# A change to a kernel

A Trainium2 kernel in raw Bass. Each change is traced through the code before it is run; then its result is given, and at the end why.

## The inputs

From the reference program:

~~~python
kernel_name = 'mk_sandwich_d2_jaxref_r8_c45b1c'
~~~

The reference program's inputs, by name, type and shape:

~~~text
L0_attn_X: float32 [2, 1024, 256]
L0_attn_Wq: float32 [256, 256]
L0_attn_bq: float32 [256]
L0_attn_Wk: float32 [256, 256]
L0_attn_bk: float32 [256]
L0_attn_Wv: float32 [256, 256]
L0_attn_bv: float32 [256]
L0_attn_Wo: float32 [256, 256]
L0_attn_bo: float32 [256]
L0_ffn_w_gate: int8 [256, 1024]
L0_ffn_w_up: int8 [256, 1024]
L0_ffn_w_down: int8 [1024, 256]
L0_ffn_s_gate: float32 [1024]
L0_ffn_s_up: float32 [1024]
L0_ffn_s_down: float32 [256]
L1_attn_W: float32 [256, 768]
L1_attn_b: float32 [768]
L1_ffn_w1: float32 [1024, 256]
L1_ffn_b1: float32 [1024]
L1_ffn_w2: float32 [256, 1024]
L1_ffn_b2: float32 [256]
~~~

## The kernel

This version passes the check below. Parts that the changes do not touch are left out, as marked.

~~~python
from contextlib import ExitStack
import numpy as np
from concourse import mybir
F32 = mybir.dt.float32
F16 = mybir.dt.float16
BF16 = mybir.dt.bfloat16
I8 = mybir.dt.int8
ALU = mybir.AluOpType
ACT = mybir.ActivationFunctionType
AX_X = mybir.AxisListType.X
P = 128
HEADS = 16
QUAD = 4
BANK = 512
EPS = 1e-5
QUANT_EPS = 1e-8
XS = 16.0
WS = 64.0
QS = 16.0
FS = 1.0 / 16.0
BIG = 3.0e38
TWICE_QQ = float(np.array([QS * QS] * 2, np.float16).view(np.float32)[0])
class Tally:
    def __init__(self, sem, step=1):
        self.sem, self.step, self.count, self.value = sem, step, 0, {}
    def mark(self, *key):
        self.count += self.step
        self.value[key] = self.count
def sandwich(nc, x_in, wq, wk, wv, wo, bqk, bv, bo, wg, wu, wd, sg, su, sd, w2, b2qkv, w1t, b1, w2t, b2, out):
    B, S, D = x_in.shape
    TOK = B * S
    NT = TOK // P
    CH = BANK
    TC = CH // P
    NC = TOK // CH
    CB = S // CH
    KC = D // P
    DH = D // HEADS
    INTER = 4 * wg.shape[1]
    FB = INTER // P
    NQ = HEADS // QUAD
    NQUADS = B * NQ
    KT = S // P
    NST = 3
    assert D == KC * P and DH * 8 == P and QUAD * 32 == P and CB == 2 and NC == 4
    whole = ExitStack()
    with whole:
        def sem(name):
            return whole.enter_context(nc.semaphore(name))
        def sb(stack, name, shape, dt):
            return stack.enter_context(nc.sbuf_tensor(name, shape, dt))
        def pb(stack, name, shape, dt):
            return stack.enter_context(nc.psum_tensor(name, shape, dt))
# ... lines 54 to 61 left out
        wu16 = sb(whole, "wu16", [P, KC, INTER], F16)
# ... lines 63 to 77 left out
        t32 = y[:].rearrange("p i d -> p (i d)").rearrange("p (a c) -> p a c", a=2)
# ... lines 79 to 84 left out
        scratch = nc.dram_tensor("qk_scratch", [HEADS, 4 * DH, TOK], F16, kind="Internal")
        den_scr = nc.dram_tensor("den_scratch", [NQUADS, QUAD, S], F32, kind="Internal")
        rec_scr = nc.dram_tensor("rec_scratch", [NQUADS, QUAD, S], F32, kind="Internal")
# ... lines 88 to 108 left out
        def then(engine, name, instruction):
            steps[name] += 1
            instruction.then_inc(step_sem[name], 1)
            engine.wait_ge(step_sem[name], steps[name])
        def ln_rows(dve, mv, stats, tiles):
            for i, t in enumerate(tiles):
                last = nc.vector.bn_stats(stats[:, i, :], t)
            then(dve, "dve", last)
            for i in range(len(tiles)):
                last = nc.vector.bn_aggr(mv[:, i, :], stats[:, i, :])
            return last
        life = ExitStack()
        VW = DH + 1
        assert (NQUADS - 1) % NST == 1
        LOADS = (((0, slice(0, 2 * DH)), (2 * DH, slice(0, DH))),
                 ((0, slice(2 * DH, 3 * DH)), (DH, slice(2 * DH, 4 * DH))))
        QK_ROWS, ROWS = 3 * DH, 3 * DH + 2
        HALF = P // 2
# ... lines 127 to 139 left out
        ps = pb(whole, "ps", [P, 8, BANK], F32)
# ... lines 141 to 156 left out
        xt_lo0 = sb(ph, "xt_lo0", [P, 2, KC, CH], F16)
        qk16 = sb(ph, "qk16", [P, 2, 4, KC, CH], F16)
        ps_t = ps[:, 0:KC, :]
        ps_v = ps[:, 2, :].rearrange("p (i d) -> p i d", i=2)
        ps_q = (ps[:, 3, :], ps[:, 7, :])
        ps_w = ps[:, 7, 0:2]
        stats_done = sem("p0_stats_done")
        rstd_done = sem("p0_rstd_done")
# ... lines 165 to 167 left out
        xt_lo_done = sem("p0_xt_lo_done")
        w0_hi_done = sem("w0_hi_done")
        w0_done = sem("w0_done")
        qk_made = sem("qk_made")
        qk_t32 = sem("qk_t32")
        qk_hi = sem("qk_hi")
        qk_lo = sem("qk_lo")
        v_made = sem("v_made")
        v_done = sem("v_done")
        wsum_done = sem("wsum_done")
        scales_made = sem("scales_made")
# ... lines 179 to 193 left out
        KINDS = [([(t, 0, 4)], (slice(t, t + 1), slice(0, 4))) for t in range(TC, KT)]
# ... lines 195 to 197 left out
        DIAGONAL = len(KINDS) - 2
        PAIRS = [(pair, kind) for pair in range(2) for kind in range(len(KINDS))]
        MAXES = 2 * len(PAIRS)
        assert sum(n for k in KINDS for _, _, n in k[0]) == KT * (KT + 1) // 2
        UNITS = [(c, j) for c in range(CB) for j in range(TC * (c + 1))]
        NU = len(UNITS)
        DIAGS = [u for u, (c, j) in enumerate(UNITS) if j >= TC * c]
        JOBS = [("q", 2, 3), ("v", 2, 1), ("q", 3, 0), ("q", 3, 1), ("v", 3, 0), ("q", 3, 2), ("q", 3, 3), ("v", 3, 1)]
        PIECES_AT = {job: (4 * n + 4, 4 * n + 6) for n, job in enumerate(JOBS)}
        PLAN = ((0, 2, 2), (0, 2, 0), (0, 2, 0), (0, 2, 0), (0, 2, 2), (0, 2, 2),
                (0, 2, 2), (0, 2, 2), (0, 2, 2), (0, 2, 0), (0, 2, 0), (0, 2, 0))
        assert sum(map(sum, PLAN)) == MAXES
        def pieces_by(n, slot):
            i, u = divmod(n, NU)
            return (i + 1) * MAXES + LEAD + sum(map(sum, PLAN[:u])) + sum(PLAN[u][:slot])
        LEAD = 8
        LAG = 2
# ... lines 215 to 233 left out
        def width(u):
            c, j = UNITS[u]
            first = max(CH * c, P * j)
            return first, CH * (c + 1) - first
        def max_slot(i, n):
            return (i * (MAXES + 1) + n) % 3
# ... lines 240 to 242 left out
        NH, NA = 6, 4
# ... lines 244 to 258 left out
        ORDER = []
        for word in (
                "WO:0.0 WO:0.1 WO:0.2 WO:0.3 STAT0:0 ADD0:0 LNS1:0 LNN1:0 TURN1:0 LOW1:0 WO:1.0 GU:0.0 WO:1.1 GU:0.1 "
                "WO:1.2 WO:1.3 GU:0.2 RECIP:7 STAT0:1 GU:0.3 GU:0.4 ADD0:1 NORM:7 GU:0.5 LNS1:1 GU:0.6 GU:0.7 TURN1:1 "
                "WO:2.0 WO:2.1 LNN1:1 WO:2.2 LOW1:1 GU:1.0 WO:2.3 GU:1.1 DOWN1:0.0 STAT0:2 GU:1.2 DOWN1:0.1 DOWN1:0.2 "
                "DOWN1:0.3 ADD0:2 GU:1.3 LNS1:2 STAT1:0 WO:3.0 GU:1.4 WO:3.1 WO:3.2 LNN1:2 WO:3.3 ADD1:0 TURN1:2 GU:1.5 "
                "STAT0:3 GU:1.6 LOW1:2 GU:1.7 GU:2.0 GU:2.1 GU:2.2 ADD0:3 GU:2.3 DOWN1:1.0 GU:2.4 DOWN1:1.1 LNS1:3 GU:2.5 "
# ... lines 266 to 278 left out
        LAST = NU * (NQUADS - 1)
        EARLY_TILE = {LAST + u: i for i, u in enumerate((0, 1, 2, 3))}
        EARLY_TURN = LAST + 10
        FIRST, LATE = ORDER[:TC + 6], ORDER[TC + 6:]
        assert FIRST[0][0] == "WO" and FIRST[-2][0] == "TURN1"
        SLOTTED = ("WO", "TURN1", "DOWN1", "TURN2", "BACK", "TURN3", "DOWN3")
        TILED = ("WO", "DOWN1", "DOWN3")
# ... lines 286 to 288 left out
        NPAIR = {"GU": FB, "QKV": 3, "UP": FB // 2}
        BLOCKED = [s for s in ORDER if s[0] in NPAIR]
        pair_use = {s: n for n, s in enumerate(BLOCKED)}
        def numbered(*kinds):
            return {s: n for n, s in enumerate(s for s in ORDER if s[0].rstrip("0123") in kinds)}
        outs, lns, turns = numbered("STAT"), numbered("LNN"), numbered("TURN")
        adds = {("STAT" + s[0][-1], *s[1:]): n + 1 for s, n in numbered("ADD").items()}
        def part_of(s):
            return slice(0, TC) if len(s) == 2 else slice(TC // 2 * s[2], TC // 2 * (s[2] + 1))
        HIDDEN = [(s[0], s[1], f) for s in BLOCKED if s[0] != "QKV"
# ... lines 299 to 301 left out
        BEFORE = {"LNS1": "STAT0", "LNS2": "STAT1", "LNS3": "STAT2", "GU": "TURN1", "QKV": "TURN2", "UP": "TURN3",
# ... lines 303 to 328 left out
        GATED = with_lag("GU", 1)
        HIGH = with_lag("GU", 1) | with_lag("UP", 2)
        LOW = with_lag("GU", 4) | with_lag("UP", 2)
        xn_turned = [filled[t] for t in turns]
        def high_half(engine, m):
            n = hiddens[HIDDEN[m][0:2]]
            engine.wait_ge(h32_done, m + 1)
            if n >= 2 and HIDDEN[m][2] == 0:
                engine.wait_ge(slot_made, down_made[n - 2])
            src, dst = h32[:, m % NH, :], h_hi[:, n % 2, HIDDEN[m][2], :]
            if HIDDEN[m][0] == "GU":
                nc.scalar.activation(dst, src, ACT.Copy).then_inc(hi_done, 1)
            else:
                nc.vector.tensor_copy(dst, src).then_inc(hi_done, 1)
# ... lines 343 to 372 left out
        def slot_index(n):
            return 0 if n < 2 else n % 2
        def slot_of(s):
            return ps_slot[slot_index(slot_use[s[0:2]])]
        def pair_of(key):
            return ps_blk[pair_use[key] % 2]
        with nc.Block() as block:
            @block.sync
            def _(sp):
                def stacks(i, *which):
                    b, g = i // NQ, i % NQ
                    m = g * QUAD * DH // P
                    if i % NQ == m * P // (QUAD * DH):
                        for c in range(CB * b, CB * (b + 1)):
                            sp.wait_ge(qk_stored[c][m], 16 * 4)
                    if i >= NST:
                        sp.wait_ge(scores_made, 2 * NU * (i - NST + 1))
                    if i < NST:
                        sp.wait_ge(stack_rows, i + 1)
                    rows = scratch[g * QUAD:(g + 1) * QUAD, :, b * S:(b + 1) * S].rearrange("(p f) r t -> f r p t", f=2)
                    for w in which:
                        for r, part in LOADS[w]:
                            for f in range(2):
                                at, n = f * HALF + r, part.stop - part.start
                                sp.dma_start((q_st, k_st)[w][i % NST][at:at + n], rows[f, part])\
                                    .then_inc(stacks_in[i % NST], 16)
                def max_rows(i):
                    sp.wait_ge(max_split, i + 1)
                    for r in range(2):
                        sp.dma_start(q_st[i % NST][QK_ROWS + r:P:HALF].rearrange("f p (t n) -> f (p t) n", n=P),
                                     max_hl[:, i % 2, r, :]).then_inc(max_rows_in[i % 2], 16)
                def store_den(i):
                    sp.wait_ge(o_copied, CB * (i + 1))
                    sp.dma_start(den_scr[i], o_sb[DH:P:32, i % 2, :]).then_inc(den_out, 16)
                def load_den(i):
                    sp.wait_ge(den_out, 16 * (i + 1))
                    sp.dma_start(den[:, i % 2, :], den_scr[i].rearrange("h (a b) -> (h a) b", b=32)).then_inc(den_in, 16)
                def spread_den(i):
                    sp.wait_ge(rec_done, i + 1)
                    sp.dma_start(rec_scr[i].rearrange("h (a b) -> (h a) b", b=32), den[:, i % 2, :]).then_inc(rec_out, 16)
                    sp.wait_ge(rec_out, 16 * (i + 1))
                    if i >= 2:
                        sp.wait_ge(attn_done, i - 1)
                    for h in range(QUAD):
                        sp.dma_start(rec_b[32 * h:32 * h + 32, i % 2, :],
                                     rec_scr[i, h, :].partition_broadcast(32)).then_inc(rec_in[i % 2], 16)
                def gather(i):
                    sp.wait_ge(attn_done, i + 1)
                    b, g = divmod(i, NQ)
                    for h in range(QUAD):
                        k, row = divmod((QUAD * g + h) * DH, P)
                        sp.dma_start(attn[row:row + DH, k, b * S:(b + 1) * S], o_sb[32 * h:32 * h + DH, i % 2, :])\
                            .then_inc(attn_in[i % 2], 16)
                def load_x(c):
                    src = x_in.rearrange("b (n p) d -> p (b n) d", p=P)[:, TC * c:TC * (c + 1), :]
                    sp.dma_start(x[:, TC * c:TC * (c + 1), :], src).then_inc(x_loaded[c], 16)
                def store_qk(c, blocks):
                    for u in blocks:
                        m = u // 2
                        heads = scratch[m * P // DH:(m + 1) * P // DH, :, c * CH:(c + 1) * CH]
                        for a, made in ((2 * (u % 2), qk_hi), (2 * (u % 2) + 1, qk_lo)):
                            sp.wait_ge(made, 4 * c + u + 1)
                            sp.dma_start(heads[:, a * DH:(a + 1) * DH, :], qk16[:, c % 2, a, m, :]).then_inc(qk_stored[c][m], 16)
                for c in range(NC):
                    load_x(c)
# ... lines 438 to 441 left out
                for dst, src in ((sg_sb, sg), (su_sb, su), (b1_sb, b1), (bl_sb, b2qkv)):
                    sp.dma_start(dst[:], src).then_inc(small_loaded, 16)
                for dst, src in ((sd_b, sd), (b2_b, b2)):
                    sp.dma_start(dst[:], src.partition_broadcast(P)).then_inc(small_loaded, 16)
                sp.dma_start(wo_sb[:], wo.rearrange("(k p) n -> p k n", p=P)).then_inc(wo_loaded, 16)
                sp.dma_start(bo_b[:], bo.partition_broadcast(P)).then_inc(small_loaded, 16)
                sp.wait_ge(w0_done, 1)
                for n, w in enumerate((wg, wu, wd)):
                    sp.dma_start(i8_words[:, n, :].rearrange("p (k n) -> p k n", n=w.shape[1]),
                                 w.rearrange("(k p) n -> p k n", p=P)).then_inc(i8_loaded, 16)
                store_qk(0, range(4))
                store_qk(1, range(2))
                stacks(0, 0, 1)
                store_qk(1, range(2, 4))
                stacks(1, 0, 1)
                store_qk(2, range(4))
                stacks(2, 0, 1)
                store_qk(3, range(4))
                max_rows(0)
                for i in range(NQUADS):
# ... lines 462 to 489 left out
            def _(pe):
                def take_slot(s):
                    n = slot_use[s[0:2]]
                    if n == 0:
                        pe.wait_ge(max_split, NQUADS)
                    elif n == 3:
                        pe.wait_ge(o_copied, CB * NQUADS)
                    else:
                        pe.wait_ge(*freed[used[n - 1 if n <= 2 else n - 2]])
                    return slot_of(s)
                def take_pair(key):
                    if pair_use[key] >= 2:
                        pe.wait_ge(*pair_freed[pair_use[key] - 2])
                    elif pair_use[key] == 0:
                        pe.wait_ge(exp_done, 2 * NU * NQUADS)
                    return pair_of(key)
                def blocks(s, halves):
                    par = turns[(BEFORE[s[0]], s[1])] % 2
                    ps = take_pair(s)
                    for i, (terms, col) in enumerate(halves):
                        cols = slice(col * P, (col + 1) * P)
                        jobs = [(w, r, k) for k in range(KC) for w, r in terms]
                        for j, (w, r, k) in enumerate(jobs):
                            last = nc.tensor.matmul(ps[:, i, :], w[:, k, cols], r[:, par, k, :],
                                                    start=j == 0, stop=j == len(jobs) - 1)
                    last.then_inc(pair_made, 1)
                def project(s):
                    c, i = s[1:3]
                    if i == 0:
# ... lines 519 to 521 left out
                        for arrived in attn_in:
                            pe.wait_ge(arrived, 16 * QUAD * (NQ // 2) * (c // CB + 1))
                        take_slot(s)
                    rows = slice((TC * c + i) * P, (TC * c + i + 1) * P)
# ... lines 526 to 580 left out
                def masks(out, half):
                    rows = slice(half * HALF, (half + 1) * HALF)
                    at = half * HALF
                    lower, upper = out[:], out.rearrange("p (b n) -> p b n", n=P)[:, :, HALF:]
                    return ((lower, pick[rows, HALF:HALF + P], behind[rows, :, at:at + P]),
                            (upper, pick[rows, 0:P], behind[rows, :, at:at + HALF]))
# ... lines 587 to 619 left out
                def turn_max(i):
                    pe.wait_ge(max_full, i + 1)
                    nc.tensor.transpose(ps_m[0:QUAD * KT, max_slot(i, MAXES), 0:P],
                                        rowmax[:, i % 2].rearrange("p h t -> p (h t)"), ident[:]).then_inc(max_turned, 1)
                def scores(i, u, pair):
                    c, j = UNITS[u]
                    first, w = width(u)
                    if u == 0 and pair == 0:
                        pe.wait_ge(max_rows_in[i % 2], 32 * (i // 2 + 1))
                        if i == 0:
                            pe.wait_ge(xt_lo_done, NC)
                            pe.wait_ge(qk_t32, 4 * NC)
                            pe.wait_ge(v_done, 2 * NC)
                    n = 2 * (i * NU + u) + pair
                    if n >= 2:
# ... lines 635 to 640 left out
                def product(i, u):
# ... lines 642 to 648 left out
                    if u in DIAGS:
                        pe.wait_ge(masked, i * len(DIAGS) + DIAGS.index(u) + 1)
                    if j == 0 and i * CB + c >= 1:
                        pe.wait_ge(o_copied, i * CB + c)
                    at = first - CH * c
                    tile = (i // NQ) * KT + j
# ... lines 655 to 660 left out
                issued = [0]
                def pieces(stop):
                    start, stop = issued[0], min(stop, NQUADS * MAXES)
                    issued[0] = max(start, stop)
                    for m in range(start, stop, 2):
                        i, k = divmod(m, MAXES)
                        piece_pair(i, k)
                        if k == 0 and i:
                            turn_max(i - 1)
                    if start < NQUADS * MAXES <= stop:
                        turn_max(NQUADS - 1)
                def turn(c):
                    pe.wait_ge(xn_done, c + 1)
                    pe.wait_ge(consts, 3)
                    if c >= 1:
                        pe.wait_ge(xt_lo_done, c)
                    for i in range(TC):
                        for k in range(KC):
                            last = nc.tensor.transpose(ps_t[:, k, i * P:(i + 1) * P], xn[:, c % 2, i, k * P:(k + 1) * P],
                                                       ident[:])
                    last.then_inc(turned, 1)
                def make_qk(c, u, between=0):
                    n = 4 * c + u
                    if u == 0:
                        pe.wait_ge(w0_done, 1)
                        pe.wait_ge(xt_lo_done, c + 1)
                    if n >= 2:
                        pe.wait_ge(qk_t32, n - 1)
                    hi, lo = xt_hi0[:, c % 2], xt_lo0[:, c % 2]
                    cols = slice(D * (u % 2) + (u // 2) * P, D * (u % 2) + (u // 2 + 1) * P)
                    terms = [(w, r, k) for k in range(KC) for w, r in ((w0_hi, hi), (w0_hi, lo), (w0_lo, hi))]
                    for j, (w, r, k) in enumerate(terms):
                        if 2 * j == len(terms):
                            pieces(between)
                        last = nc.tensor.matmul(ps_q[u % 2], w[:, k, cols], r[:, k, :], start=j == 0, stop=j == len(terms) - 1)
                    last.then_inc(qk_made, 1)
                def make_v(c, half, between=0):
                    if 2 * c + half:
                        pe.wait_ge(v_done, 2 * c + half)
                    hi, lo = xt_hi0[:, c % 2], xt_lo0[:, c % 2]
                    for i in range(2):
                        if i:
                            pieces(between)
                        rows = slice((2 * half + i) * P, (2 * half + i + 1) * P)
                        terms = [(r, w, k) for k in range(KC) for r, w in ((hi, w0_hi), (hi, w0_lo), (lo, w0_hi))]
                        for j, (r, w, k) in enumerate(terms):
                            last = nc.tensor.matmul(ps_v[:, i, :], r[:, k, rows], w[:, k, 2 * D:3 * D],
                                                    start=j == 0, stop=j == len(terms) - 1)
                    last.then_inc(v_made, 1)
                turn(0)
                for c in range(CB + 1):
                    for u in range(4 if c < CB else 3):
                        make_qk(c, u)
                        if u == 0:
                            turn(c + 1)
                        if u % 2:
                            make_v(c, u // 2)
                pieces(2)
                for kind, c, n in JOBS:
                    between, behind_it = PIECES_AT[kind, c, n]
                    if kind == "q":
                        make_qk(c, n, between)
                    else:
                        make_v(c, n, between)
                    pieces(behind_it)
                pieces(pieces_by(0, 0))
                pe.wait_ge(act_step, 2)
                pe.wait_ge(qk_t32, 4 * NC)
                nc.tensor.matmul(ps_w, ones[:], wsum[:], start=True, stop=True).then_inc(wsum_all, 1)
                for n in range(NQUADS * NU):
                    i, u = divmod(n, NU)
# ... lines 732 to 746 left out
            def _(act):
                sc = 1.0 / (XS * WS)
                def stage(s):
# ... lines 750 to 774 left out
                    elif kind == "QKV" and s[2] < 2:
                        f = s[2]
                        act.wait_ge(pair_made, pair_use[s] + 1)
                        for i in range(2):
# ... lines 779 to 782 left out
                            else:
                                if c >= 1:
                                    act.wait_ge(kv_done, 2 * (c - 1) + i + 1)
                                nc.scalar.activation(kt32[:, i, :], src, ACT.Identity, bias=bias, scale=sc).then_inc(k_done, 1)
                            if 4 * c + 2 * f + i:
                                act.wait_ge(q_done, 4 * c + 2 * f + i)
# ... lines 789 to 793 left out
                def copy_out(n):
                    i, c = divmod(n, CB)
                    act.wait_ge(pv_done, i * NU + (TC if c == 0 else NU))
                    if i >= 2 and c == 0:
                        act.wait_ge(attn_in[i % 2], 16 * QUAD * (i // 2))
                    nc.scalar.activation(o_sb[:, i % 2, c * CH:(c + 1) * CH], ps_o, ACT.Copy).then_inc(o_copied, 1)
# ... lines 800 to 805 left out
                def high(c):
                    act.wait_ge(turned, c + 1)
                    if c >= 2:
                        act.wait_ge(v_made, 2 * (c - 1))
                        act.wait_ge(qk_made, 4 * (c - 1))
                    nc.scalar.activation(xt_hi0[:, c % 2], ps_t, ACT.Copy).then_inc(xt_hi_done, 1)
                def weight_sum(i):
                    act.wait_ge(tern_loaded, 32)
                    then(act, "act", nc.scalar.activation(below[:], w12f[:, i, :], ACT.Abs, accum_out=wsum[:, i:i + 1]))
                def widen(n, dst):
                    act.wait_ge(i8_loaded, 48)
                    nc.scalar.activation(dst[:].rearrange("p a b -> p (a b)"), i8[:, n, :], ACT.Copy).then_inc(i8_cast, 1)
                high(0)
                act.wait_ge(bq_done, 1)
                for c in range(NC):
                    for u in range(4):
                        n, a, m = 4 * c + u, u % 2, u // 2
                        act.wait_ge(qk_made, n + 1)
                        if n >= 2:
                            act.wait_ge(qk_lo, n - 1)
                        nc.scalar.activation(t32[:, n % 2, :], ps_q[u % 2], ACT.Identity,
                                             bias=bqk16[:, 2 * a + m:2 * a + m + 1], scale=QS / (XS * WS)).then_inc(qk_t32, 1)
                        act.wait_ge(qk_t32, n + 1)
                        if c >= 2:
                            act.wait_ge(qk_stored[c - 2][m], 16 * 4)
                        nc.scalar.activation(qk16[:, c % 2, 2 * a, m, :], t32[:, n % 2, :], ACT.Copy).then_inc(qk_hi, 1)
                        if u == 0 and c + 1 < NC:
                            high(c + 1)
                        if (c, u) == (2, 2):
                            weight_sum(0)
                        elif (c, u) == (2, 3):
                            weight_sum(1)
                        elif (c, u) == (3, 0):
                            act.wait_ge(wl_loaded, 16)
                            nc.scalar.activation(wl_hi[:], wlf[:], ACT.Copy, scale=WS).then_inc(wl_hi_done, 1)
                        elif (c, u) == (3, 1):
                            widen(0, wg16)
                        elif (c, u) == (3, 2):
                            widen(1, wu16)
                widen(2, wd16)
                act.wait_ge(wsum_all, 1)
                nc.scalar.activation(thr[:, 0, :], ps_w, ACT.Copy, scale=1.0 / (D * INTER)).then_inc(wsum_done, 1)
# ... lines 848 to 870 left out
            def _(pool):
                def rstd(var, dst, scale, done):
                    then(pool, "pool", nc.gpsimd.tensor_scalar(dst, var, EPS, None, ALU.add))
                    last = nc.gpsimd.tensor_tensor(dst, dst, minus_half[:, 0:dst.shape[1]], ALU.pow)
                    if scale != 1.0:
                        then(pool, "pool", last)
                        last = nc.gpsimd.tensor_scalar(dst, dst, scale, None, ALU.mult)
                    last.then_inc(done, 1)
                def stage(s):
# ... lines 880 to 894 left out
                    elif kind == "FACTOR":
                        b = c
                        pool.wait_ge(q_done, 4 * CB * (b + 1))
                        pool.wait_ge(kv_done, 2 * CB * (b + 1))
                        t = tot[:, b]
                        then(pool, "pool", nc.gpsimd.tensor_tensor(t, sums[:, :, :, CB * b], sums[:, :, :, CB * b + 1], ALU.add))
# ... lines 901 to 904 left out
                    for m in LOW.get(s, ()):
# ... lines 906 to 909 left out
                        nc.gpsimd.tensor_tensor(h_lo[:, n % 2, f, :], h32[:, m % NH, :], h_hi[:, n % 2, f, :],
                                                ALU.subtract).then_inc(lo_done, 1)
                def normalise(i):
                    pool.wait_ge(rec_in[i % 2], 16 * QUAD * (i // 2 + 1))
                    pool.wait_ge(o_copied, CB * (i + 1))
                    nc.gpsimd.tensor_tensor(o_sb[:, i % 2, :], o_sb[:, i % 2, :], rec_b[:, i % 2, :], ALU.mult).then_inc(attn_done, 1)
                then(pool, "pool", nc.gpsimd.memset(ident[:], 0.0))
# ... lines 917 to 928 left out
                def rstd_of(c):
                    pool.wait_ge(stats_done, c + 1)
                    if c >= 2:
                        pool.wait_ge(xn_done, c - 1)
                    r = rstd0[:, c % 2, :]
                    then(pool, "pool", nc.gpsimd.tensor_scalar(r, mv0[:, c % 2, :, 1], EPS, None, ALU.add))
                    then(pool, "pool", nc.gpsimd.tensor_tensor(r, r, minus_half[:, 0:TC], ALU.pow))
                    nc.gpsimd.tensor_scalar(r, r, XS, None, ALU.mult).then_inc(rstd_done, 1)
# ... lines 937 to 944 left out
                for half in range(2):
                    rows = slice(half * HALF, (half + 1) * HALF)
                    nc.gpsimd.tensor_copy(pick[rows, HALF:P], ident[rows, rows]).then_inc(masks_made, 1)
                    pool.wait_ge(masks_made, 3 + half)
                nc.gpsimd.memset(v_aug[:, :, 0:HEADS * VW].rearrange("p n (h e) -> p n h e", e=VW)[:, :, :, DH], 1.0).then_inc(v_ones, 1)
                nc.gpsimd.memset(v_aug[:, :, HEADS * VW:], 1.0).then_inc(v_ones, 1)
                def bias_parts(n, b):
                    rest = below[:, 0:4 * D].bitcast(F32).rearrange("p (n d) -> p n d", n=2)
                    then(pool, "pool", nc.gpsimd.tensor_copy(bias3[:, n, :], b[:]))
                    then(pool, "pool", nc.gpsimd.tensor_tensor(rest[:, n, :], b[:], bias3[:, n, :], ALU.subtract))
                    then(pool, "pool", nc.gpsimd.tensor_copy(bias3[32:64, n, :], rest[32:64, n, :]))
                    then(pool, "pool", nc.gpsimd.tensor_copy(bias3[64:96, n, :], rest[64:96, n, :]))
                    then(pool, "pool", nc.gpsimd.tensor_tensor(rest[64:96, n, :], rest[64:96, n, :], bias3[64:96, n, :],
                                                               ALU.subtract))
                    nc.gpsimd.tensor_copy(bias3[64:96, n, :], rest[64:96, n, :]).then_inc(bias_made, 1)
                    pool.wait_ge(bias_made, n + 1)
                for c in range(2, NC):
                    rstd_of(c)
                for c in range(NC):
                    for u in range(4):
                        n, a, m = 4 * c + u, u % 2, u // 2
                        pool.wait_ge(qk_hi, n + 1)
                        if c >= 2:
                            pool.wait_ge(qk_stored[c - 2][m], 16 * 4)
# ... lines 969 to 1002 left out
            def _(dve):
                def stage(s):
# ... lines 1005 to 1008 left out
                    elif kind.startswith("STAT"):
# ... lines 1010 to 1018 left out
                        if outs[s]:
                            dve.wait_ge(owed_done, min(outs[s], 3 * NC))
                        src = src[:, part]
                        if kind == "STAT1":
                            row = sd_b[:].unsqueeze(1).broadcast_to([P, TC, D])
                            nc.vector.tensor_tensor(y[:], src, row, ALU.mult).then_inc(slot_free, 1)
                            dve.wait_ge(*freed[source])
                            src = y
# ... lines 1027 to 1099 left out
                    if kind in ("UP", "DOWN3"):
                        for m in HIGH.get(s, ()):
                            high_half(dve, m)
                def maxima(i, n):
                    pair, kind = PAIRS[n // 2]
                    h, (blocks, (tiles, slots)) = 2 * (n % 2) + pair, KINDS[kind]
                    dve.wait_ge(max_made, i * MAXES + n + 1)
                    if i == 0 and n == 0:
                        dve.wait_ge(masks_made, 1)
                    dst = parts[:, i % 2, h, tiles, slots]
                    src = ps_m[:, max_slot(i, n), :].rearrange("p (a b k) -> p a b k", a=dst.shape[1], b=dst.shape[2])
                    nc.vector.tensor_reduce(dst, src, axis=AX_X, op=ALU.max).then_inc(max_read, 1)
                def finish_max(i):
                    dve.wait_ge(max_read, MAXES * (i + 1))
                    nc.vector.tensor_reduce(rowmax[:, i % 2], parts[:, i % 2], axis=AX_X, op=ALU.max).then_inc(max_full, 1)
                def split_max(i):
                    dve.wait_ge(max_turned, i + 1)
                    if i >= 2:
                        dve.wait_ge(max_rows_in[i % 2], 32 * (i // 2))
                    src = ps_m[0:QUAD * KT, max_slot(i, MAXES), 0:P]
                    hi, lo = max_hl[:, i % 2, 0, :], max_hl[:, i % 2, 1, :]
                    then(dve, "dve", nc.vector.tensor_scalar(hi, src, -1.0 / (QS * QS), None, ALU.mult))
                    nc.vector.scalar_tensor_tensor(lo, src, -1.0 / (QS * QS), hi, ALU.mult, ALU.subtract).then_inc(max_split, 1)
                def reciprocals(i):
                    dve.wait_ge(den_in, 16 * (i + 1))
                    nc.vector.reciprocal(den[:, i % 2, :], den[:, i % 2, :]).then_inc(rec_done, 1)
                def ternary(n):
                    if n == 0:
                        dve.wait_ge(tern_loaded, 32)
                        dve.wait_ge(thr_made, 1)
                        dve.wait_ge(act_step, 2)
                        dve.wait_ge(bias_made, 2)
                    then(dve, "dve", nc.vector.tensor_scalar(below[:], w12f[:, n, :], thr[:, 1, n:n + 1], None, ALU.is_lt))
                    then(dve, "dve", nc.vector.scalar_tensor_tensor(
                        (w1_16, w2_16)[n][:].rearrange("p a b -> p (a b)"), w12f[:, n, :], thr[:, 0, n:n + 1], below[:],
                        ALU.is_gt, ALU.subtract))
                def ln(c):
                    dve.wait_ge(x_loaded[c], 16)
                    if c >= 2:
                        dve.wait_ge(rstd_done, c - 1)
                        dve.wait_ge(stats_done, c)
                    ln_rows(dve, mv0[:, c % 2], stats0, [x[:, TC * c + i, :] for i in range(TC)]).then_inc(stats_done, 1)
                def normalise(c):
                    dve.wait_ge(rstd_done, c + 1)
                    dve.wait_ge(stats_done, c + 1)
                    if c >= 2:
                        dve.wait_ge(turned, c - 1)
                    for i in range(TC):
                        last = nc.vector.tensor_scalar(xn[:, c % 2, i, :], x[:, TC * c + i, :], mv0[:, c % 2, i, 0:1],
                                                       rstd0[:, c % 2, i:i + 1], ALU.subtract, ALU.mult)
                    last.then_inc(xn_done, 1)
                def low(c):
                    dve.wait_ge(xt_hi_done, c + 1)
                    if c >= 2:
                        dve.wait_ge(v_made, 2 * (c - 1))
                        dve.wait_ge(qk_made, 4 * (c - 1))
                    nc.vector.tensor_tensor(xt_lo0[:, c % 2], ps_t, xt_hi0[:, c % 2], ALU.subtract).then_inc(xt_lo_done, 1)
                def copy_v(c, half):
                    dve.wait_ge(v_made, 2 * c + half + 1)
                    if c == 0:
                        dve.wait_ge(bqk_loaded, 32)
                    for i in range(2):
                        last = nc.vector.scalar_tensor_tensor(
                            v_aug[:, TC * c + 2 * half + i, 0:HEADS * VW].rearrange("p (h e) -> p h e", e=VW)[:, :, 0:DH],
                            ps_v[:, i, :].rearrange("p (h d) -> p h d", d=DH),
                            1.0 / (XS * WS), bv_b[:].rearrange("p (h d) -> p h d", d=DH), ALU.mult, ALU.add)
                    last.then_inc(v_done, 1)
                ln(0)
                normalise(0)
# ... lines 1169 to 1177 left out
                for c in range(2, NC):
                    ln(c)
                begun = 0
                for c in range(NC):
                    if c + 1 < NC:
                        low(c + 1)
                    for half in range(2):
                        if ("v", c, half) in PIECES_AT:
                            upto = PIECES_AT["v", c, half][0]
                            for n in range(begun, upto):
                                maxima(0, n)
                            begun = upto
                        copy_v(c, half)
                        if half == 0 and c + 2 < NC:
                            normalise(c + 2)
                for i in range(NQUADS):
                    for n in range(begun if i == 0 else 0, MAXES):
                        maxima(i, n)
# ... lines 1196 to 1209 left out
def kernel(**inputs):
# ... lines 1211 to 1215 left out
    def columns(v):
        return np.ascontiguousarray(v.reshape(-1, 128).T)
    def words(v):
        return np.ascontiguousarray(v).view(np.int32)
# ... lines 1220 to 1231 left out
    for name, v in arrays.items():
        v = np.ascontiguousarray(v)
        fed[f"in_{name}"] = v
        args.append(nc.dram_tensor(f"in_{name}", list(v.shape), mb.dt.from_np(v.dtype), kind="ExternalInput").ap())
    shape = a["L0_attn_X"].shape
    out = nc.dram_tensor("out_x", list(shape), mb.dt.float32, kind="ExternalOutput").ap()
# ... lines 1238 to 1240 left out
~~~

## The check

Each version is built for the chip and then run in the instruction-level simulator with its race detector on. The run must end, and the outputs must be finite and agree with the reference within bounds. A version can fail by a data race, a semaphore race, a deadlock, NaN or inf, wrong values, a read of memory that it has not written, or a refusal by the build. The simulator fills memory that was never written with NaN and refuses most reads of bytes that still belong to an earlier tile.

## Change 1, to the kernel above

~~~diff
--- before.py
+++ after.py
@@ -157,8 +157,7 @@
         xt_lo0 = sb(ph, "xt_lo0", [P, 2, KC, CH], F16)
         qk16 = sb(ph, "qk16", [P, 2, 4, KC, CH], F16)
         ps_t = ps[:, 0:KC, :]
-        ps_v = ps[:, 2, :].rearrange("p (i d) -> p i d", i=2)
-        ps_q = (ps[:, 3, :], ps[:, 7, :])
+        ps_job = (ps[:, 2, :], ps[:, 7, :])
         ps_w = ps[:, 7, 0:2]
         stats_done = sem("p0_stats_done")
         rstd_done = sem("p0_rstd_done")
@@ -168,11 +167,10 @@
         xt_lo_done = sem("p0_xt_lo_done")
         w0_hi_done = sem("w0_hi_done")
         w0_done = sem("w0_done")
-        qk_made = sem("qk_made")
+        job_made = sem("job_made")
         qk_t32 = sem("qk_t32")
         qk_hi = sem("qk_hi")
         qk_lo = sem("qk_lo")
-        v_made = sem("v_made")
         v_done = sem("v_done")
         wsum_done = sem("wsum_done")
         scales_made = sem("scales_made")
@@ -202,8 +200,23 @@
         UNITS = [(c, j) for c in range(CB) for j in range(TC * (c + 1))]
         NU = len(UNITS)
         DIAGS = [u for u, (c, j) in enumerate(UNITS) if j >= TC * c]
-        JOBS = [("q", 2, 3), ("v", 2, 1), ("q", 3, 0), ("q", 3, 1), ("v", 3, 0), ("q", 3, 2), ("q", 3, 3), ("v", 3, 1)]
-        PIECES_AT = {job: (4 * n + 4, 4 * n + 6) for n, job in enumerate(JOBS)}
+        STEPS = []
+        for word in ("T0 q0.0 T1 q0.1 q1.0 q1.1 v0.0 v0.1 q0.2 q0.3 T2 v1.0 "
+                     "v1.1 q1.2 q1.3 T3 q2.0 v2.0 q2.1 q2.2 q2.3 v2.1 q3.0 v3.0 q3.1 q3.2 q3.3 v3.1").split():
+            STEPS.append((word[0], *(int(n) for n in word[1:].split("."))))
+        JOBS = [step for step in STEPS if step[0] != "T"]
+        job = {step: n for n, step in enumerate(JOBS)}
+        q_use = {step[1:]: n for n, step in enumerate(step for step in JOBS if step[0] == "q")}
+        v_use = {step[1:]: n for n, step in enumerate(step for step in JOBS if step[0] == "v")}
+        last_of = [max(n for step, n in job.items() if step[1] == c) for c in range(NC)]
+        BEGIN = job["v", 1, 0]
+        PAIRS_AT = {}
+        for n in range(BEGIN + 1, len(JOBS)):
+            at = 2 * (n - BEGIN - 1)
+            PAIRS_AT[JOBS[n]] = tuple(1 + (len(PAIRS) - 1) * (at + h) // (2 * (len(JOBS) - BEGIN - 1)) for h in (1, 2))
+        assert PAIRS_AT[JOBS[-1]][1] == len(PAIRS)
+        def bank_of(step):
+            return ps_job[job[step] % 2]
         PLAN = ((0, 2, 2), (0, 2, 0), (0, 2, 0), (0, 2, 0), (0, 2, 2), (0, 2, 2),
                 (0, 2, 2), (0, 2, 2), (0, 2, 2), (0, 2, 0), (0, 2, 0), (0, 2, 0))
         assert sum(map(sum, PLAN)) == MAXES
@@ -431,7 +444,7 @@
                         m = u // 2
                         heads = scratch[m * P // DH:(m + 1) * P // DH, :, c * CH:(c + 1) * CH]
                         for a, made in ((2 * (u % 2), qk_hi), (2 * (u % 2) + 1, qk_lo)):
-                            sp.wait_ge(made, 4 * c + u + 1)
+                            sp.wait_ge(made, q_use[c, u] + 1)
                             sp.dma_start(heads[:, a * DH:(a + 1) * DH, :], qk16[:, c % 2, a, m, :]).then_inc(qk_stored[c][m], 16)
                 for c in range(NC):
                     load_x(c)
@@ -449,13 +462,14 @@
                 for n, w in enumerate((wg, wu, wd)):
                     sp.dma_start(i8_words[:, n, :].rearrange("p (k n) -> p k n", n=w.shape[1]),
                                  w.rearrange("(k p) n -> p k n", p=P)).then_inc(i8_loaded, 16)
-                store_qk(0, range(4))
+                store_qk(0, range(2))
                 store_qk(1, range(2))
                 stacks(0, 0, 1)
+                stacks(1, 0, 1)
+                store_qk(0, range(2, 4))
                 store_qk(1, range(2, 4))
-                stacks(1, 0, 1)
+                stacks(2, 0, 1)
                 store_qk(2, range(4))
-                stacks(2, 0, 1)
                 store_qk(3, range(4))
                 max_rows(0)
                 for i in range(NQUADS):
@@ -679,24 +693,31 @@
                             last = nc.tensor.transpose(ps_t[:, k, i * P:(i + 1) * P], xn[:, c % 2, i, k * P:(k + 1) * P],
                                                        ident[:])
                     last.then_inc(turned, 1)
-                def make_qk(c, u, between=0):
-                    n = 4 * c + u
-                    if u == 0:
+                def take_bank(step):
+                    if job[step] < 2:
                         pe.wait_ge(w0_done, 1)
-                        pe.wait_ge(xt_lo_done, c + 1)
-                    if n >= 2:
-                        pe.wait_ge(qk_t32, n - 1)
+                    else:
+                        freed_by = JOBS[job[step] - 2]
+                        if freed_by[0] == "q":
+                            pe.wait_ge(qk_t32, q_use[freed_by[1:]] + 1)
+                        else:
+                            pe.wait_ge(v_done, v_use[freed_by[1:]] + 1)
+                    pe.wait_ge(xt_lo_done, step[1] + 1)
+                    return bank_of(step)
+                def make_qk(step, between):
+                    c, u = step[1:]
+                    to = take_bank(step)
                     hi, lo = xt_hi0[:, c % 2], xt_lo0[:, c % 2]
                     cols = slice(D * (u % 2) + (u // 2) * P, D * (u % 2) + (u // 2 + 1) * P)
                     terms = [(w, r, k) for k in range(KC) for w, r in ((w0_hi, hi), (w0_hi, lo), (w0_lo, hi))]
                     for j, (w, r, k) in enumerate(terms):
                         if 2 * j == len(terms):
                             pieces(between)
-                        last = nc.tensor.matmul(ps_q[u % 2], w[:, k, cols], r[:, k, :], start=j == 0, stop=j == len(terms) - 1)
-                    last.then_inc(qk_made, 1)
-                def make_v(c, half, between=0):
-                    if 2 * c + half:
-                        pe.wait_ge(v_done, 2 * c + half)
+                        last = nc.tensor.matmul(to, w[:, k, cols], r[:, k, :], start=j == 0, stop=j == len(terms) - 1)
+                    last.then_inc(job_made, 1)
+                def make_v(step, between):
+                    c, half = step[1:]
+                    to = take_bank(step).rearrange("p (i d) -> p i d", i=2)
                     hi, lo = xt_hi0[:, c % 2], xt_lo0[:, c % 2]
                     for i in range(2):
                         if i:
@@ -704,25 +725,22 @@
                         rows = slice((2 * half + i) * P, (2 * half + i + 1) * P)
                         terms = [(r, w, k) for k in range(KC) for r, w in ((hi, w0_hi), (hi, w0_lo), (lo, w0_hi))]
                         for j, (r, w, k) in enumerate(terms):
-                            last = nc.tensor.matmul(ps_v[:, i, :], r[:, k, rows], w[:, k, 2 * D:3 * D],
+                            last = nc.tensor.matmul(to[:, i, :], r[:, k, rows], w[:, k, 2 * D:3 * D],
                                                     start=j == 0, stop=j == len(terms) - 1)
-                    last.then_inc(v_made, 1)
-                turn(0)
-                for c in range(CB + 1):
-                    for u in range(4 if c < CB else 3):
-                        make_qk(c, u)
-                        if u == 0:
-                            turn(c + 1)
-                        if u % 2:
-                            make_v(c, u // 2)
-                pieces(2)
-                for kind, c, n in JOBS:
-                    between, behind_it = PIECES_AT[kind, c, n]
-                    if kind == "q":
-                        make_qk(c, n, between)
+                    last.then_inc(job_made, 1)
+                PIECES = 2
+                for step in STEPS:
+                    between, behind_it = (PIECES * n for n in PAIRS_AT.get(step, (0, 0)))
+                    if step[0] == "T":
+                        turn(step[1])
+                    elif step[0] == "q":
+                        make_qk(step, between)
                     else:
-                        make_v(c, n, between)
-                    pieces(behind_it)
+                        make_v(step, between)
+                    if step == JOBS[BEGIN]:
+                        pieces(PIECES)
+                    else:
+                        pieces(behind_it)
                 pieces(pieces_by(0, 0))
                 pe.wait_ge(act_step, 2)
                 pe.wait_ge(qk_t32, 4 * NC)
@@ -806,8 +824,7 @@
                 def high(c):
                     act.wait_ge(turned, c + 1)
                     if c >= 2:
-                        act.wait_ge(v_made, 2 * (c - 1))
-                        act.wait_ge(qk_made, 4 * (c - 1))
+                        act.wait_ge(job_made, last_of[c - 2] + 1)
                     nc.scalar.activation(xt_hi0[:, c % 2], ps_t, ACT.Copy).then_inc(xt_hi_done, 1)
                 def weight_sum(i):
                     act.wait_ge(tern_loaded, 32)
@@ -817,31 +834,31 @@
                     nc.scalar.activation(dst[:].rearrange("p a b -> p (a b)"), i8[:, n, :], ACT.Copy).then_inc(i8_cast, 1)
                 high(0)
                 act.wait_ge(bq_done, 1)
-                for c in range(NC):
-                    for u in range(4):
-                        n, a, m = 4 * c + u, u % 2, u // 2
-                        act.wait_ge(qk_made, n + 1)
+                for kind, *at in STEPS:
+                    if kind == "T" and at[0]:
+                        high(at[0])
+                    elif kind == "q":
+                        c, u = at
+                        n, a, m = q_use[c, u], u % 2, u // 2
+                        act.wait_ge(job_made, job[kind, c, u] + 1)
                         if n >= 2:
                             act.wait_ge(qk_lo, n - 1)
-                        nc.scalar.activation(t32[:, n % 2, :], ps_q[u % 2], ACT.Identity,
+                        nc.scalar.activation(t32[:, n % 2, :], bank_of(("q", c, u)), ACT.Identity,
                                              bias=bqk16[:, 2 * a + m:2 * a + m + 1], scale=QS / (XS * WS)).then_inc(qk_t32, 1)
                         act.wait_ge(qk_t32, n + 1)
                         if c >= 2:
                             act.wait_ge(qk_stored[c - 2][m], 16 * 4)
                         nc.scalar.activation(qk16[:, c % 2, 2 * a, m, :], t32[:, n % 2, :], ACT.Copy).then_inc(qk_hi, 1)
-                        if u == 0 and c + 1 < NC:
-                            high(c + 1)
-                        if (c, u) == (2, 2):
+                        if (c, u) == (2, 1):
                             weight_sum(0)
                         elif (c, u) == (2, 3):
                             weight_sum(1)
                         elif (c, u) == (3, 0):
                             act.wait_ge(wl_loaded, 16)
                             nc.scalar.activation(wl_hi[:], wlf[:], ACT.Copy, scale=WS).then_inc(wl_hi_done, 1)
-                        elif (c, u) == (3, 1):
+                        elif (c, u) == (3, 2):
                             widen(0, wg16)
-                        elif (c, u) == (3, 2):
-                            widen(1, wu16)
+                widen(1, wu16)
                 widen(2, wd16)
                 act.wait_ge(wsum_all, 1)
                 nc.scalar.activation(thr[:, 0, :], ps_w, ACT.Copy, scale=1.0 / (D * INTER)).then_inc(wsum_done, 1)
@@ -960,9 +977,10 @@
                     pool.wait_ge(bias_made, n + 1)
                 for c in range(2, NC):
                     rstd_of(c)
-                for c in range(NC):
-                    for u in range(4):
-                        n, a, m = 4 * c + u, u % 2, u // 2
+                for kind, *at in JOBS:
+                    if kind == "q":
+                        c, u = at
+                        n, a, m = q_use[c, u], u % 2, u // 2
                         pool.wait_ge(qk_hi, n + 1)
                         if c >= 2:
                             pool.wait_ge(qk_stored[c - 2][m], 16 * 4)
@@ -1151,17 +1169,17 @@
                 def low(c):
                     dve.wait_ge(xt_hi_done, c + 1)
                     if c >= 2:
-                        dve.wait_ge(v_made, 2 * (c - 1))
-                        dve.wait_ge(qk_made, 4 * (c - 1))
+                        dve.wait_ge(job_made, last_of[c - 2] + 1)
                     nc.vector.tensor_tensor(xt_lo0[:, c % 2], ps_t, xt_hi0[:, c % 2], ALU.subtract).then_inc(xt_lo_done, 1)
                 def copy_v(c, half):
-                    dve.wait_ge(v_made, 2 * c + half + 1)
+                    dve.wait_ge(job_made, job["v", c, half] + 1)
                     if c == 0:
                         dve.wait_ge(bqk_loaded, 32)
+                    src = bank_of(("v", c, half)).rearrange("p (i d) -> p i d", i=2)
                     for i in range(2):
                         last = nc.vector.scalar_tensor_tensor(
                             v_aug[:, TC * c + 2 * half + i, 0:HEADS * VW].rearrange("p (h e) -> p h e", e=VW)[:, :, 0:DH],
-                            ps_v[:, i, :].rearrange("p (h d) -> p h d", d=DH),
+                            src[:, i, :].rearrange("p (h d) -> p h d", d=DH),
                             1.0 / (XS * WS), bv_b[:].rearrange("p (h d) -> p h d", d=DH), ALU.mult, ALU.add)
                     last.then_inc(v_done, 1)
                 ln(0)
@@ -1178,18 +1196,24 @@
                 for c in range(2, NC):
                     ln(c)
                 begun = 0
-                for c in range(NC):
-                    if c + 1 < NC:
-                        low(c + 1)
-                    for half in range(2):
-                        if ("v", c, half) in PIECES_AT:
-                            upto = PIECES_AT["v", c, half][0]
-                            for n in range(begun, upto):
-                                maxima(0, n)
-                            begun = upto
-                        copy_v(c, half)
-                        if half == 0 and c + 2 < NC:
-                            normalise(c + 2)
+                out_by = 0
+                for step in STEPS:
+                    if step in PAIRS_AT and step[0] == "v":
+                        out_by = 2 * PAIRS_AT[step][0]
+                    if step[0] in "Tv":
+                        for n in range(begun, out_by):
+                            maxima(0, n)
+                        begun = max(begun, out_by)
+                    if step[0] == "v":
+                        copy_v(*step[1:])
+                    elif step[0] == "T" and step[1]:
+                        low(step[1])
+                        if step[1] + 1 < NC:
+                            normalise(step[1] + 1)
+                    if step == JOBS[BEGIN]:
+                        out_by = 2
+                    elif step in PAIRS_AT:
+                        out_by = 2 * PAIRS_AT[step][1]
                 for i in range(NQUADS):
                     for n in range(begun if i == 0 else 0, MAXES):
                         maxima(i, n)
~~~

### Trace

1. The hunks in order:
 - PSUM names: `ps_v` (bank 2) and `ps_q` (banks 3, 7) become `ps_job` (banks 2, 7). `ps_w` stays in bank 7.
 - Semaphores: `qk_made` and `v_made` become one `job_made`.
 - Tables: `STEPS`, `JOBS`, `job`, `q_use`, `v_use`, `last_of`, `BEGIN`, `PAIRS_AT`, `bank_of` replace the old `JOBS` and `PIECES_AT`.
 - SP: `store_qk` waits on `q_use`; the stores and `stacks` are reordered.
 - PE: `take_bank`, `make_qk`, `make_v` and one loop over `STEPS`.
 - ACT: the `high` wait, loop order, `weight_sum(0)` at (2,1), `widen` later.
 - Pool: the low-half loop follows `JOBS`.
 - DVE: the `low` and `copy_v` waits, and the loop over `STEPS` with `out_by`.

2. Tables. DH=16, so D=256, KC=2; CH=512, CB=2, so S=1024, KT=8. JOBS are 0 q0.0, 1 q0.1, 2 q1.0, 3 q1.1, 4 v0.0, 5 v0.1, 6 q0.2, 7 q0.3, 8 v1.0, 9 v1.1, 10 q1.2, 11 q1.3, 12 q2.0, 13 v2.0, 14 q2.1, 15 q2.2, 16 q2.3, 17 v2.1, 18 q3.0, 19 v3.0, 20 q3.1, 21 q3.2, 22 q3.3, 23 v3.1. `last_of` = 7, 11, 17, 23. BEGIN = 8. PLAN sums to 36 = MAXES, so PAIRS has 18. The last `PAIRS_AT` is 1 + 17*29//30 = 17 and 1 + 17*30//30 = 18, so the assert holds. `v_use` equals 2c+half, hence `v_done` counts keep their meaning.

3. Bank reuse. Can a job overwrite its bank before the reader is done? Job 2 waits `qk_t32`≥1 (q0.0 read); job 6 is freed by v0.0 through `v_done`≥1; job 10 by v1.0 with `v_done`≥3; job 23 by q3.2 (job 21) with `qk_t32`≥15. ACT produces `qk_t32` in `q_use` order and DVE `v_done` in v order, so the counts identify the right readers. The increment in `copy_v` sits on the second instruction, and the Trainium skill states VectorE's queue is strict FIFO. Consecutive jobs are in different banks, so a read and the next job's writes do not collide.

4. `xt_hi0`/`xt_lo0` reuse. Does `high(2)` overwrite chunk 0 while q0.3 still reads it? It waits `job_made`≥8, which counts jobs 0..7, all of chunk 0. `high(3)` waits 12, covering q1.3. `low` uses the same counts. PE matmuls complete in program order, so one cumulative semaphore is sound. `take_bank` holds each job for `xt_lo_done`≥c+1, and `low` itself waited for `xt_hi_done`. For `ps_t`, `turn(c)` waits `xt_lo_done`≥c, unchanged.

5. Turn order and deadlock. PE: T0, q0.0, T1, q0.1, q1.0. q1.0 needs `xt_lo_done`≥2: ACT does q0.0 then `high(1)`, DVE does `low(1)`. T2 needs `xn_done`≥3: `normalise(2)` runs on DVE at T1 after `low(1)`. T3 needs `xn_done`≥4: `normalise(3)` at T2. ACT reaches T2 after q0.3, and PE issues T2 after q0.3, whose bank wait on v0.1 (`v_done`≥2) comes from DVE, which has v0.1 before T2. No cycle. `low(0)` and `normalise(1)` sit in left-out DVE lines; the old loop likewise began at `low(1)` and `normalise(2)`, so the set of calls is the same.

6. Max pieces. Three slots: a piece p presumably waits for the read of p-3 (`piece_pair` left out). After v1.0 PE issues 0,1. DVE at v1.1 does maxima 0,1, then `copy_v(1,1)`. PE finishes v1.1, then issues 2,3; 3 needs read 0, already placed. At T3 `out_by` = 8: DVE wants 2..7, and PE has issued those behind q1.1's successors q1.2 (to 6) and q1.3 (to 8), before T3. At v2.0 the pair is (6,6): PE issues 10,11 inside v2.0, DVE reads 8..11 before `copy_v(2,0)`. At v2.1 DVE reads 12..19; PE issued up to 20 behind q2.3. At v3.0 DVE reads 20..23, and q3.0 issued up to 24. At v3.1 DVE reads 24..33, and PE issues to 34 between the halves. 34 and 35 follow and DVE reads them in the final loop, since `begun` is 34. Could DVE wait for a piece that PE issues only after a bank DVE must free? The bank waits met before those pieces are v_done 3..6, all satisfied by earlier `copy_v` calls. No cycle.

7. The new sharing: v3.1 is job 23, so it lies in bank 7, where `ps_w` is written. Previously v was in bank 2 and `pe.wait_ge(qk_t32, 4 * NC)` freed bank 7. Now no `v_done` wait stands directly before the `ps_w` matmul. Is `copy_v(3,1)` ordered? `pieces(pieces_by(0, 0))` runs to 36+8 = 44 before it. At m=36, `i, k = divmod(m, MAXES)` gives (1,0), so `turn_max(0)` is issued, with `pe.wait_ge(max_full, i + 1)`. `finish_max(0)` waits `max_read`≥36, which needs maxima 34,35, issued on DVE after `copy_v(3,1)`. With the strict FIFO of that engine, `max_full`=1 comes after the copy. Ordered.

8. Later users of banks 2 and 7: `scores` waits `xt_lo_done` NC, `qk_t32` 16, `v_done` 8 on its first unit. Closed by that line for the readers of the jobs.

9. SP. `store_qk(0, 0:2)` waits `qk_hi`/`qk_lo` 1,2; `store_qk(1, 0:2)` waits 3,4. `stacks(0)` has m=0 and waits `qk_stored[0][0]`, `[1][0]` at 64 (two u by two halves, four DMAs). `stacks(1)` also has m=0 and needs no further `qk_stored` wait. `stacks(2)` has m=1, 2%4 = 1*128/64 = 2, and waits `[0][1]`, `[1][1]`, stored just before. The `stack_rows` increments are left out. At q2.0 ACT and Pool wait `qk_stored[0][0]`, stored first; q2.2 waits `[0][1]`, stored before `stacks(2)`. Nothing chunk 2 needs sits behind `store_qk(2)`.

10. `t32` and `qk16`. ACT's n≥2 wait is `qk_lo`≥n-1, and Pool uses the same `q_use` order, so the t32 slot n%2 agrees on both. Each qk16 (c%2, m) cell waits its own `qk_stored[c-2][m]`.

11. `below`. `weight_sum(0)` now follows q2.1 and writes `below`, which Pool's `bias_parts` uses as `rest`. The calls of `bias_parts` lie in left-out lines after the Pool loop's head. If after the loop, Pool has seen `qk_hi`≥16, later than both `weight_sum` calls on ACT, whose `then` waits for completion. If inside, the order cannot be judged. `widen(1)` moves later but keeps its place between `widen(0)` and `widen(2)`, so `i8_cast` counts mean the same.

12. Weighing. No fault follows from the printed lines. The riskiest access is the `ps_w` matmul in bank 7 after v3.1, closed by `pe.wait_ge(max_full, i + 1)` in `turn_max(0)`. Residual doubt lies in the hidden `bias_parts` and `stack_rows` positions. The forecast is a pass.

Verdict before the run: it passes the check (chance of passing: 80 in 100).

### Result

The version passed the check.

## Why change 1 passed

A near version deadlocked:

~~~text
DeadlockException: Deadlock detected!
simulate(): machine quiescent with 10 timeline(s) still parked — deadlock:
  Core 0: ACT waits for PE, PE waits for DVE, DVE waits for ACT.
  Core 0: ACT is stuck at I-4204 (EventSemaphore, just before kernel.py:846): job_made (Sem137) is 11 and must be >= 12. PE I-556 (Matmult, kernel.py:716) would add 1, but comes 8 instructions after I-547, where PE is stuck; 12 more instructions would add to it.
  Core 0: PE is stuck at I-547 (Matmult, kernel.py:631): max_read (Sem154) is 2 and must be >= 3. DVE I-5881 (TensorReduce, kernel.py:1129) would add 1, but comes 2 instructions after I-5878, where DVE is stuck; 285 more instructions would add to it.
[cut]
~~~

From that version to this one:

~~~diff
--- before.py
+++ after.py
@@ -1197,16 +1197,22 @@
                     ln(c)
                 begun = 0
+                out_by = 0
                 for step in STEPS:
-                    if step[0] == "T" and step[1]:
+                    if step in PAIRS_AT and step[0] == "v":
+                        out_by = 2 * PAIRS_AT[step][0]
+                    if step[0] in "Tv":
+                        for n in range(begun, out_by):
+                            maxima(0, n)
+                        begun = max(begun, out_by)
+                    if step[0] == "v":
+                        copy_v(*step[1:])
+                    elif step[0] == "T" and step[1]:
                         low(step[1])
                         if step[1] + 1 < NC:
                             normalise(step[1] + 1)
-                    elif step[0] == "v":
-                        if step in PAIRS_AT:
-                            upto = 2 * PAIRS_AT[step][0]
-                            for n in range(begun, upto):
-                                maxima(0, n)
-                            begun = upto
-                        copy_v(*step[1:])
+                    if step == JOBS[BEGIN]:
+                        out_by = 2
+                    elif step in PAIRS_AT:
+                        out_by = 2 * PAIRS_AT[step][1]
                 for i in range(NQUADS):
                     for n in range(begun if i == 0 else 0, MAXES):
~~~

The change moves the piece reads on DVE into the `STEPS` order. The easiest place to break is T3, where piece 5, issued behind q1.2, reuses a slot under `max_slot` (`% 3`), so it needs the read of piece 2, `max_read` 3. The wait itself sits in left-out code; the message shows the value.

The near version read pieces only at a "v" step. After 0 and 1 at v1.1, DVE went to `low(3)`, whose wait is `xt_hi_done` 4. That comes from `high(3)`, which needs `job_made` 12, and ACT's read of q1.3 before it needs 12 as well. Job 11, q1.3, is issued behind piece 5. The message fits: PE stuck at `max_read` 2 of 3, ACT at `job_made` 11 of 12, DVE stuck 2 instructions before the read. Its line for DVE's own semaphore is cut, but its first line says that DVE waits for ACT, and the wait on ACT at that place is `low(3)`'s `xt_hi_done`.

Here `out_by` is 8 after q1.3, and `if step[0] in "Tv":` runs `maxima(0, n)` for 2 to 7 before `low(3)`. These need only pieces up to 7, which PE issues behind q1.3, before T3. The rule, from the code and the message: the DVE reads that PE's pieces wait for must come before any DVE wait that depends on a job behind those pieces.

On a chip. No chip run of this version is shown, and a pass in the simulator leaves that open.

The trace in hindsight. The forecast was right. Step 6 decided it, placing the reads of 2 to 7 at T3. It did not state that they come before `low(3)`, nor that piece 5 needs read 2, and the last step ranked `ps_w` as the riskiest access instead.

Step 6 is false in "v_done 3..6": q3.2, job 21, is freed by v3.0 and waits `v_done` 7, which `copy_v(3,0)` supplies.

Step 6 guessed the slot wait in left-out `piece_pair`; the message confirms it at `max_read` 3. Steps 5, 7, 9 and 11 also lean on left-out DVE, Pool and `stack_rows` lines. The pass settles the doubts over `bias_parts` and `stack_rows` for the check.

To carry over. When one engine both drains a small ring of slots and supplies operands to the producer, check at every step, not only those that drain, that the reads the producer needs come before any wait that depends on work behind them.
